# A change to a kernel

A Trainium2 kernel in raw Bass. Each change is traced through the code before it is run; then its result is given, and at the end why.

## The inputs

From the reference program:

~~~python
kernel_name = 'mk_adj_ffn_d1_adj_r2_d91a1e'
~~~

The reference program's inputs, by name, type and shape:

~~~text
x: float32 [1354, 512]
adj: float32 [1354, 1354]
L0_gnn_adj_scaling_factor: float32 []
L0_gnn_weight: float32 [512, 512]
L0_gnn_wgt_alpha: float32 []
L0_gnn_act_alpha: float32 []
L0_gnn_act_alpha2: float32 []
L0_ffn_Wr: float32 [512, 4]
L0_ffn_br: float32 [4]
L0_ffn_ln_g: float32 [4, 512]
L0_ffn_ln_b: float32 [4, 512]
L0_ffn_W_attn: float32 [4, 512, 1536]
L0_ffn_b_attn: float32 [4, 1536]
L0_ffn_W_proj: float32 [4, 512, 512]
L0_ffn_b_proj: float32 [4, 512]
~~~

## The kernel

This version passes the check below. Parts that the changes do not touch are left out, as marked.

~~~python
import concourse.bass as bass
from concourse import mybir
from contextlib import ExitStack
F32 = mybir.dt.float32
F16 = mybir.dt.float16
ALU = mybir.AluOpType
ACT = mybir.ActivationFunctionType
AXX = mybir.AxisListType.X
N, D, E, H = 1354, 512, 4, 16
HD = D // H
P = 128
T = -(-N // P)
TW = [min(P, N - P * t) for t in range(T)]
NP = T * P
QW = 512
NB = -(-N // QW)
BW = [min(QW, N - QW * c) for c in range(NB)]
BT = [list(range(4 * c, min(4 * c + 4, T))) for c in range(NB)]
C = D // P
KC = E * C
G = D // P
HG = P // HD
VW = 2 * HD + 1
NMM = 3 * KC + 1
NBLK = 3 * NB
RING = 4
SR = 7
N_CONSTS = 18
X_LOADS = [(0, T // 2), (T // 2, T - 1)]
LATE = 99512
EPS = 1e-5
MAGIC = 1.5 * 2.0 ** 23
XS = 2.0 ** -10
AS = 2.0 ** 6
MS = 2.0 ** 6
BIG = 2.0 ** 15
SCALE = HD ** -0.5
ROWS = [(c, r) for c in range(NB) for r in BT[0] + (BT[1] if c else []) + (BT[2] if c > 1 else [])]
NR = len(ROWS)
MAXP = [(t, p) for t in range(T) for p in range(t // 4 + 1)]
NM = len(MAXP)
NPC = NM + NB
VSTEPS = NB
PRE = 1
SLOTS = HG * NR
STEPS = PRE + SLOTS + 5
PV_LAG = 3
def row_of(k):
    return k - PRE if 0 <= k - PRE < SLOTS else None
def pieces_of(k):
    if not 0 <= k - PRE < SLOTS:
        return []
    j, s = divmod(k - PRE, NR)
    out = []
    for p in range(NPC):
        at = p * 16 // NM if p < NM else 18 + p - NM
        if at == s:
            out.append((j + 1) * NPC + p)
    return out
def proj_by(k):
    return NBLK * NMM * min(max(k + 1, 0), STEPS - 7) // (STEPS - 7)
def blocks_of(k):
    return [n for n in range(NBLK) if proj_by(k - 1) < NMM * (n + 1) <= proj_by(k)]
TURNS = 2 * T
ITEMS = [("turn", 0, m) for m in range(T)] + [("bias", 0, m) for m in range(T)] \
    + [("expert", e, m) for e in range(E) for m in range(T)]
def items_of(k):
    def by(k):
        at = (TURNS + 2 * (len(ITEMS) - TURNS)) * min(max(k - PRE, 0), SLOTS) // SLOTS
        return min(at, TURNS + (at - TURNS) // 2) if at > TURNS else at
    return range(by(k - 1), by(k))
def max_count(q):
    return q // NPC * NM + min(q % NPC, NM)
def row_count(q):
    return q // NPC * NB + max(q % NPC - NM, 0)
MID_STEPS = T + 7
CHUNKS = NB * KC
MADE_BY = {T: 4, T + 1: 6, T + 2: 8, T + 3: 12, T + 4: 14, T + 5: 16, T + 6: 18}
BEHIND = 2
QUARTERS_AT = {0: (0, 1), 1: (2, 3), 3: (4, 5), 4: (6, 7), 6: (8, 9), 7: (10, 11)}
QUARTERS = 12
EVAC_AT = KC + 6
FIRST_BANKS = ((1, 2, 3), (4, 5, 0))
def chunks_of(s):
    return range(MADE_BY.get(s - 1, 0), MADE_BY[s]) if s in MADE_BY else range(0)
def projected_of(s):
    return range(max(MADE_BY.get(s - 1, 0) - BEHIND, 0), MADE_BY[s] - BEHIND) if s in MADE_BY else range(0)
def root_of(m, q):
    return 2 + (max(2 * m - 1, 0) if q == 0 else min(2 * m + 2, 2 * T - 1))
def gnn_moe_attention(nc, x, adjt, scal, gw, wr, br, lng, lnb, wa, ba, wp, bp, out):
    ctx = ExitStack()
    with ctx:
        def sb(name, shape, dt):
            return ctx.enter_context(nc.sbuf_tensor(name, shape, dt))
        def sem(name):
            return ctx.enter_context(nc.semaphore(name))
# ... lines 97 to 112 left out
        a_parts, _ = carve(a_arena, 0, [2, KC, N], F16)
# ... lines 114 to 120 left out
        score_rows = sb("score_rows", [96, N], F16)
        bias_rows = sb("bias_rows", [96, 3 * D], F16)
        bproj_rows = sb("bproj_rows", [96, D], F16)
# ... lines 124 to 130 left out
        stats = sb("stats", [P, 52], F32)
        tile_stats = sb("tile_stats", [P, SR, 24], F32)
        x_stats = sb("x_stats", [P, 2, T, 2], F32)
# ... lines 134 to 148 left out
        adj_parts, o = carve(late, 0, [2, T, N], F16)
# ... lines 150 to 162 left out
        ADJ_STAGE = 4
        adj_stage, o = carve(a_arena, 0, [ADJ_STAGE, N], F32)
        xqT, o = carve(a_arena, o, [2, C, N], F16)
        xq, o = carve(a_arena, o, [2, 2, D], F16)
        xe, o = carve(a_arena, o, [T, D], F32)
# ... lines 168 to 176 left out
        braw = wstage[:, :, :].rearrange("p a b -> p (a b)")
# ... lines 178 to 181 left out
        def xnT_of(c):
            return xnT_last if c == 2 else xnT[:, c]
        one = stats[:, 50:51]
        sc96 = sb("sc96", [P, 2, 96], F16)
        x1_dram = nc.dram_tensor("x1_scratch", (N, D), F32, kind="Internal").ap()
        ps = ctx.enter_context(nc.psum_tensor("ps", [P, 8, QW], F32))
        def bank16(b):
            return ps[:, b, :].bitcast(F16)
        def turned(bank):
            return bank.rearrange("p (c n) -> p c n", c=C)
        def w_part(i, part, kc):
            return wq_part[:, part, kc, :] if i == 0 else wkv_part[:, part, kc, i - 1, :]
        def first_w(i, part, kc):
            return wq_part[:, part, kc, :] if i == 0 else a_parts[:, part, kc, QW * 2 + P * (i - 1):QW * 2 + P * i]
        consts_loaded = sem("consts_loaded")
        consts_made = sem("consts_made")
        biases_loaded = sem("biases_loaded")
        biases_split = sem("biases_split")
        wraw_loaded = sem("wraw_loaded")
        xe_loaded = [sem(f"xe_loaded{i}") for i in range(3)]
        xe_quantised = sem("xe_quantised")
        xq_hi = sem("xq_hi")
        adj_loaded = [sem(f"adj_loaded{i}") for i in range(ADJ_STAGE)]
        adj_scaled = sem("adj_scaled")
        adj_hi = sem("adj_hi")
        adj_lo = sem("adj_lo")
        dve_link = sem("dve_link")
        var_ready = sem("var_ready")
        rstd_ready = sem("rstd_ready")
# ... lines 211 to 232 left out
        score_rows_ready = sem("score_rows_ready")
# ... lines 234 to 244 left out
        proj_done = sem("proj_done")
        proj_hi = sem("proj_hi")
        proj_lo = sem("proj_lo")
# ... lines 248 to 279 left out
        def _(sp):
            for dst, src in ((s4[:, :], scal), (lnp[:, 0, :], lng), (lnp[:, 1, :], lnb),
                             (br_sb[:, :], br), (wr_sb[:, :, :], wr)):
                sp.dma_start(dst, src).then_inc(consts_loaded, 16)
            sp.dma_start(wraw, gw).then_inc(wraw_loaded, 16)
            for i, (a, b) in enumerate(X_LOADS):
                sp.dma_start(xe[:, a:b, :], x[P * a:P * b, :].rearrange("(t p) d -> p t d", p=P))\
                    .then_inc(xe_loaded[i], 16)
            sp.dma_start(xe[:TW[-1], T - 1, :], x[P * (T - 1):N, :]).then_inc(xe_loaded[2], 16)
            for t in range(ADJ_STAGE):
                sp.dma_start(adj_stage[:TW[t], t, :], adjt[P * t:P * t + TW[t], :]).then_inc(adj_loaded[t], 16)
            for q in range(3):
                sp.dma_start(braw[32 * q:32 * q + E, 0:3 * D], ba).then_inc(biases_loaded, 16)
                sp.dma_start(braw[32 * q:32 * q + E, 3 * D:4 * D], bp).then_inc(biases_loaded, 16)
            for t in range(ADJ_STAGE, T):
                sp.wait_ge(adj_lo, t - ADJ_STAGE + 1)
                sp.dma_start(adj_stage[:TW[t], t % ADJ_STAGE, :], adjt[P * t:P * t + TW[t], :])\
                    .then_inc(adj_loaded[t % ADJ_STAGE], 16)
            for t in range(T):
                if t >= 2:
                    sp.wait_ge(x1_ready, t - 1)
                sp.dma_start(xm[:TW[t], t % 2, :], x[P * t:P * t + TW[t], :]).then_inc(xm_loaded[t % 2], 16)
                if t >= 1:
                    sp.wait_ge(x1_ready, t)
                    sp.dma_start(x1_dram[P * (t - 1):P * t, :], x1t[:, (t - 1) % 2, :])\
                        .then_inc(x1_stored[(t - 1) % 2], 16)
            sp.wait_ge(x1_ready, T)
            sp.dma_start(x1_dram[P * (T - 1):N, :], x1t[:TW[-1], (T - 1) % 2, :])\
                .then_inc(x1_stored[(T - 1) % 2], 16)
            sp.wait_ge(w_split, QUARTERS)
            sp.wait_ge(gnn_done, T)
            sp.dma_start(wkv_part[:, :, :, :, :], a_parts[:, :, :, QW * 2:QW * 2 + 2 * P]
                         .rearrange("p a k (i f) -> p a k i f", i=2)).then_inc(w_moved, 16)
            def load_stack(j):
                for q, (part_q, part_k) in enumerate(((0, 0), (1, 0), (0, 1))):
                    for stack, i, part in ((stack_q, 0, part_q), (stack_k, 1, part_k)):
                        sp.dma_start(stack[32 * q:32 * q + HD, j, 0:N],
                                     flat[HD * j:HD * j + HD, part, i, :]).then_inc(qk_loaded[j], 16)
            for i in range(2):
                sp.wait_ge(x1_stored[i], 16 * len(range(i, T, 2)))
            sp.wait_ge(proj_lo, NBLK)
            for j in range(HG):
                load_stack(j)
            with sp.Fori(0, G - 1) as g:
                sp.wait_ge(proj_lo, g * NBLK + NBLK + 2 * NB)
                for j in range(HG):
                    sp.wait_ge(scores_done, g * SLOTS + (j + 1) * NR)
                    load_stack(j)
            sp.wait_ge(proj_done, G * NBLK)
            sp.dma_start(acc[:, 0:T - 1, :], x1_dram[0:P * (T - 1), :].rearrange("(t p) d -> p t d", p=P))\
                .then_inc(x1_loaded, 16)
            sp.dma_start(acc[:TW[-1], T - 1, :], x1_dram[P * (T - 1):N, :]).then_inc(x1_loaded, 16)
            for t in range(T):
                sp.wait_ge(last_added, E * (t + 1))
                sp.dma_start(out[P * t:P * t + TW[t], :], acc[:TW[t], t, :]).then_inc(out_stored, 16)
            sp.wait_ge(out_stored, 16 * T)
        @block.gpsimd
        def _(pool):
            made = [0]
            def step(ins):
                made[0] += 1
                ins.then_inc(consts_made, 1)
                pool.wait_ge(consts_made, made[0])
            for m in (ident32, ident16, neg_ident, mask):
                step(pool.memset(m[:], 0.0))
# ... lines 345 to 360 left out
            assert made[0] == N_CONSTS
            def inverse_root(n, w, dst, src):
                pool.wait_ge(var_ready, n + 1)
                pool.tensor_tensor(dst, src, stats[:w, 11:12], ALU.pow).then_inc(rstd_ready, 1)
            inverse_root(0, P, stats[:, 10:11], stats[:, 9:10])
            pool.wait_ge(var_ready, 2)
            pool.tensor_tensor(x_stats[:, 1, :, 0], x_stats[:, 0, :, 1], minus_half[:, 0:T], ALU.pow)\
                .then_inc(rstd_ready, 1)
            for t in range(T):
                pool.wait_ge(xq_hi, t + 1)
                if t >= 2:
                    pool.wait_ge(xq_transposed, t - 1)
                pool.tensor_tensor(xq[:TW[t], t % 2, 1], xe[:TW[t], t, :], xq[:TW[t], t % 2, 0],
                                   ALU.subtract).then_inc(xq_ready, 1)
                pool.wait_ge(adj_hi, t + 1)
                pool.tensor_tensor(adj_parts[:TW[t], 1, t, :], adj_stage[:TW[t], t % ADJ_STAGE, :],
                                   adj_parts[:TW[t], 0, t, :], ALU.subtract).then_inc(adj_lo, 1)
            def load_w(s):
                pool.dma_start(wstage[:, :, :], wa[s]).then_inc(w_loaded, 16)
            def split_w(i, s):
                n = QUARTERS + s - 3
                pool.wait_ge(w_loaded, s * 16 + 16)
                dst = [w_part(i, part, slice(0, KC)) for part in range(2)]
                pool.tensor_tensor(dst[0], wstage[:, :, :], one[:, 0:1].unsqueeze(2).to_broadcast([P, KC, P]),
                                   ALU.mult).then_inc(w_hi, 1)
                pool.wait_ge(w_hi, n + 1)
                pool.tensor_tensor(dst[1], wstage[:, :, :], dst[0], ALU.subtract).then_inc(w_split, 1)
            def lo_part(n):
                if n % 2 == 0:
                    c, kc = divmod(n, KC)
                    if n == 2 * KC:
                        pool.wait_ge(w_moved, 16)
                    pool.wait_ge(a_hi_dve, n // 2 + 1)
                    pool.tensor_tensor(a_parts[:, 1, kc, QW * c:QW * c + BW[c]], as_t[:, n % RING, :BW[c]],
                                       a_parts[:, 0, kc, QW * c:QW * c + BW[c]], ALU.subtract).then_inc(a_lo_pool, 1)
            pool.wait_ge(biases_split, 2)
            load_w(0)
            for s in range(MID_STEPS):
                for m, q in ((s, 0), (s - 1, 1)):
                    if 0 <= m < T:
                        inverse_root(root_of(m, q), TW[m], tile_stats[:TW[m], m % SR, 22:23],
                                     tile_stats[:TW[m], m % SR, 21:22])
                for p in QUARTERS_AT.get(s, ()):
                    i, kcs = p // 4, slice(p % 4 * 4, p % 4 * 4 + 4)
                    pool.wait_ge(w_hi, p + 1)
                    pool.tensor_tensor(first_w(i, 1, kcs), wstage[:, kcs, :], first_w(i, 0, kcs),
                                       ALU.subtract).then_inc(w_split, 1)
                    if p % 4 == 3 and i < 2:
                        pool.wait_ge(w_split, p + 1)
# ... lines 410 to 420 left out
            step(pool.memset(v_tiles[:, :, :, 2 * HD:VW], 1.0))
            pool.wait_ge(proj_done, NBLK - 2)
            with pool.Fori(0, G - 1) as g:
                for i in range(3):
                    pool.wait_ge(w_split, g * 3 + QUARTERS + i)
                    load_w(g * 3 + 3 + i)
                    pool.wait_ge(proj_done, g * NBLK + (NB, NBLK - 1, NBLK)[i])
                    split_w(i, g * 3 + 3 + i)
            for q in range(KC // 4):
                pool.wait_ge(w_split if q == 0 else wp_split, QUARTERS + 3 * (G - 1) if q == 0 else q)
                pool.dma_start(wp_stage, wp[:, 4 * q:4 * q + 4, :]).then_inc(wp_loaded, 16)
                pool.wait_ge(wp_loaded, 16 * q + 16)
                if q == 0:
                    pool.wait_ge(proj_done, G * NBLK)
                pool.tensor_tensor(wp_parts[:, 0, 4 * q:4 * q + 4, :], wp_stage,
                                   one[:, 0:1].unsqueeze(2).to_broadcast([P, KC // 4, D]), ALU.mult).then_inc(wp_hi, 1)
                pool.wait_ge(wp_hi, q + 1)
                pool.tensor_tensor(wp_parts[:, 1, 4 * q:4 * q + 4, :], wp_stage,
                                   wp_parts[:, 0, 4 * q:4 * q + 4, :], ALU.subtract).then_inc(wp_split, 1)
        @block.scalar
        def _(act):
            act.wait_ge(gnn_scales, 1)
            for s in range(T + 3):
                if s < T:
                    w = TW[s]
                    act.wait_ge(xe_quantised, s + 1)
                    if s >= 2:
                        act.wait_ge(xq_transposed, s - 1)
                    act.activation(xq[:w, s % 2, 0], xe[:w, s, :], ACT.Copy).then_inc(xq_hi, 1)
                    act.wait_ge(adj_scaled, s + 1)
                    act.activation(adj_parts[:w, 0, s, :], adj_stage[:w, s % ADJ_STAGE, :], ACT.Copy)\
                        .then_inc(adj_hi, 1)
                t = s - 1
                if 0 <= t < T:
                    act.wait_ge(xq_transposed, t + 1)
                    act.activation(xqT[:, :, :, P * t:P * t + TW[t]],
                                   bank16(t % 2).rearrange("p (h c n) -> p h c n", h=2, c=C)[:, :, :, :TW[t]],
                                   ACT.Copy).then_inc(xqT_ready, 1)
                t = s - 3
                if t >= 0:
                    act.wait_ge(sup_done, t + 1)
                    if t >= 2:
                        act.wait_ge(sup_read, t - 1)
                    act.activation(stmp[:TW[t], t % 2], ps[:TW[t], 2 + t % 2, :], ACT.Relu,
                                   scale=stats[:TW[t], 17:18]).then_inc(sup_scaled, 1)
            def transposed(m):
                act.wait_ge(xn_transposed, m + 1)
                act.activation(xnT_of(m // 4)[:, :, P * (m % 4):P * (m % 4) + TW[m]],
                               ps[:, 4, :].rearrange("p (c n) -> p c n", c=C)[:, :, :TW[m]],
                               ACT.Copy).then_inc(xnT_ready, 1)
            def router(m):
                act.wait_ge(logits_ready, m + 1)
                act.activation(tile_stats[:TW[m], m % SR, 8:12], tile_stats[:TW[m], m % SR, 4:8], ACT.Exp,
                               bias=tile_stats[:TW[m], m % SR, 12:13],
                               accum_out=tile_stats[:TW[m], m % SR, 13:14]).then_inc(router_exp, 1)
            def rows(m):
                act.wait_ge(score_transposed, m + 1)
                act.activation(score_rows[:, P * m:P * m + TW[m]],
                               bank16(0)[0:96, 0:TW[m]], ACT.Copy).then_inc(score_rows_ready, 1)
            def hi_part(n):
                c, kc = divmod(n, KC)
                act.wait_ge(as_ready, n + 1)
                act.activation(a_parts[:, 0, kc, QW * c:QW * c + BW[c]], as_t[:, n % RING, :BW[c]],
                               ACT.Copy).then_inc(a_hi_act, 1)
            def expert_input(n):
                c, kc = divmod(n, KC)
                if n == 2 * KC:
                    act.wait_ge(w_moved, 16)
                if n >= RING:
                    act.wait_ge(as_ready, n - RING + 1)
                act.activation(u_t[:, n % RING, :BW[c]], xnT_of(c)[:, kc % C, :BW[c]], ACT.Identity,
                               scale=lnp[:, 0, kc:kc + 1], bias=lnp[:, 1, kc:kc + 1]).then_inc(u_ready, 1)
                if n % 2 == 0 and n >= 2:
                    hi_part(n - 1)
            def proj_evac(g, n, bank, first=False):
                i, c = divmod(n, NB)
                if i < 2 and not first:
                    for j in range(HG):
                        act.wait_ge(qk_loaded[j], g * 96)
                act.activation(flat[:, 0, i, QW * c:QW * c + BW[c]], ps[:, bank, :BW[c]],
                               ACT.Copy).then_inc(proj_hi, 1)
# ... lines 502 to 519 left out
            def first_evac(c):
                for i in range(3):
                    act.wait_ge(proj_done, 3 * c + i + 1)
                    proj_evac(0, NB * i + c, FIRST_BANKS[c % 2][i], first=True)
# ... lines 524 to 532 left out
            def max_row(g, q):
                j, p = divmod(q, NPC)
                if p >= NM:
                    c = p - NM
                    act.wait_ge(piece_done, g * HG * NPC + q + 1)
                    act.activation(stack_q[96:97, j % HG, QW * c:QW * c + BW[c]],
                                   ps[0:1, 4 + q % 2, :BW[c]], ACT.Copy).then_inc(max_row_written, 1)
            for q in range(NPC):
                max_row(0, q)
            def group(g, with_next):
                for k in range(STEPS):
# ... lines 544 to 561 left out
                    R = row_of(k)
# ... lines 563 to 578 left out
                    if with_next:
                        for n in blocks_of(k):
                            act.wait_ge(proj_done, g * NBLK + NBLK + n + 1)
                            proj_evac(g + 1, n, n % 2)
                    L = row_of(k - PV_LAG - 1)
                    if L is not None and (L % NR == NR - 1 or ROWS[L % NR][0] != ROWS[L % NR + 1][0]):
                        B = L // NR * NB + ROWS[L % NR][0]
# ... lines 586 to 598 left out
            for m in range(T):
                act.wait_ge(last_turned, m + 1)
                act.activation(ctxT[:, 0, C - 1, P * m:P * m + TW[m]], ps[:, m % 2, :TW[m]],
                               ACT.Copy).then_inc(last_hi, 1)
        @block.vector
        def _(dve):
            links = [0]
            def link(ins):
                links[0] += 1
                ins.then_inc(dve_link, 1)
                dve.wait_ge(dve_link, links[0])
            def inverse_root(n, ins):
                ins.then_inc(var_ready, 1)
                dve.wait_ge(rstd_ready, n + 1)
            V = nc.vector
            dve.wait_ge(consts_loaded, 16 * 5)
            dve.wait_ge(consts_made, N_CONSTS)
            link(V.reciprocal(stats[:, 20:24], s4[:, 0:4]))
            link(V.tensor_scalar(stats[:, 20:21], stats[:, 20:21], AS, None, ALU.mult))
            link(V.tensor_scalar(stats[:, 16:17], s4[:, 2:3], 1.0 / 15.0, 1.0 / XS, ALU.mult, ALU.mult))
            link(V.tensor_scalar(stats[:, 17:18], s4[:, 1:2], 1.0 / 7.0, None, ALU.mult))
            link(V.tensor_tensor(stats[:, 17:18], stats[:, 17:18], stats[:, 16:17], ALU.mult))
            link(V.tensor_scalar(stats[:, 18:19], s4[:, 3:4], 1.0 / 15.0, 1.0 / AS, ALU.mult, ALU.mult))
            V.tensor_scalar(stats[:, 18:19], stats[:, 18:19], s4[:, 0:1], None, ALU.mult).then_inc(gnn_scales, 1)
            for t in range(T):
                if t in [a for a, _ in X_LOADS] + [T - 1]:
                    i = 2 if t == T - 1 else [a for a, _ in X_LOADS].index(t)
                    dve.wait_ge(xe_loaded[i], 16)
                w, st = TW[t], tile_stats[:TW[t], t % SR, :]
                if t >= 1:
                    dve.wait_ge(dve_link, links[0])
                ins = V.bn_stats(st[:, 0:6], xe[:w, t, :])
                link(ins)
                link(V.bn_aggr(x_stats[:w, 0, t, :], st[:, 0:6]))
            x_var = V.tensor_scalar(x_stats[:, 0, :, 1], x_stats[:, 0, :, 1], EPS, None, ALU.add)
            link(x_var)
            dve.wait_ge(wraw_loaded, 16)
            for c in range(C):
                ins = V.bn_stats(stats[:, 24 + 6 * c:30 + 6 * c], wraw[:, D * c:D * c + D])
            link(ins)
            link(V.bn_aggr(stats[:, 0:2], stats[:, 24:24 + 6 * C]))
            V.tensor_copy(stats[:, 2:4], stats[:, 0:2]).then_inc(wstat_in, 1)
            dve.wait_ge(wstat_out, 1)
            link(V.tensor_scalar(stats[:, 4:6], ps[:, 4, 0:2], 1.0 / P, None, ALU.mult))
            link(V.tensor_tensor(stats[:, 6:7], stats[:, 0:1], stats[:, 4:5], ALU.subtract))
            V.tensor_tensor(stats[:, 8:9], stats[:, 6:7], stats[:, 6:7], ALU.mult).then_inc(wstat_in, 1)
            dve.wait_ge(wstat_out, 2)
            link(V.tensor_scalar(stats[:, 9:10], ps[:, 5, 0:1], 1.0 / P, stats[:, 5:6], ALU.mult, ALU.add))
            V.tensor_scalar(stats[:, 9:10], stats[:, 9:10], float(D * D) / (D * D - 1), None,
                            ALU.mult).then_inc(var_ready, 1)
            inverse_root(1, V.tensor_copy(x_stats[:, 1, :, 1], x_stats[:, 0, :, 1]))
            link(V.tensor_scalar(wtmp, wraw, stats[:, 4:5], stats[:, 10:11], ALU.subtract, ALU.mult))
            link(V.tensor_scalar(wraw, wtmp, stats[:, 21:22], 1.0, ALU.mult, ALU.min))
            link(V.tensor_scalar(wtmp, wraw, -1.0, 7.0, ALU.max, ALU.mult))
            V.tensor_scalar(wint.rearrange("p c n -> p (c n)"), wtmp, MAGIC, MAGIC, ALU.add,
                            ALU.subtract).then_inc(wint_ready, 1)
            dve.wait_ge(biases_loaded, 16 * 6)
            for rows_, at, n in ((bias_rows, 0, 3 * D), (bproj_rows, 3 * D, D)):
                for q in range(3):
                    p0, p1 = 32 * q, 32 * q + E
                    link(V.tensor_copy(rows_[p0:p1, 0:n], braw[p0:p1, at:at + n]))
                V.tensor_tensor(rows_[64:64 + E, 0:n], braw[64:64 + E, at:at + n], rows_[64:64 + E, 0:n],
                                ALU.subtract).then_inc(biases_split, 1)
            def quantise_x(t):
                w = TW[t]
                link(V.tensor_scalar(xtmp[:w, 0], xe[:w, t, :], x_stats[:w, 0, t, 0:1], x_stats[:w, 1, t, 0:1],
                                     ALU.subtract, ALU.mult))
                link(V.tensor_scalar(xtmp[:w, 1], xtmp[:w, 0], stats[:w, 22:23], 1.0, ALU.mult, ALU.min))
                link(V.tensor_scalar(xtmp[:w, 0], xtmp[:w, 1], 15.0, MAGIC, ALU.mult, ALU.add))
                V.tensor_scalar(xe[:w, t, :], xtmp[:w, 0], MAGIC, XS, ALU.subtract, ALU.mult)\
                    .then_inc(xe_quantised, 1)
            def scale_adj(t):
                dve.wait_ge(adj_loaded[t % ADJ_STAGE], 16 * (t // ADJ_STAGE + 1))
                V.tensor_scalar(adj_stage[:TW[t], t % ADJ_STAGE, :], adj_stage[:TW[t], t % ADJ_STAGE, :],
                                stats[:TW[t], 20:21], None, ALU.mult).then_inc(adj_scaled, 1)
            def quantise_support(t):
                w = TW[t]
                dve.wait_ge(sup_scaled, t + 1)
                V.tensor_scalar(stmp[:w, t % 2], stmp[:w, t % 2], stats[:w, 23:24], 1.0, ALU.mult,
                                ALU.min).then_inc(dve_link, 1)
                links[0] += 1
                dve.wait_ge(dve_link, links[0])
                link(V.tensor_scalar(stmp[:w, t % 2], stmp[:w, t % 2], 15.0, MAGIC, ALU.mult, ALU.add))
                V.tensor_scalar(sup_q[:w, t, :], stmp[:w, t % 2], MAGIC, None, ALU.subtract).then_inc(sup_read, 1)
            for s in range(T + 4):
                if s < T:
                    if s >= 1:
                        dve.wait_ge(xe_quantised, s)
                    quantise_x(s)
                    scale_adj(s)
                if s >= 4:
                    quantise_support(s - 4)
            dve.wait_ge(wstat_out, 3)
            link(V.tensor_copy(stats[:, 12:16], ps[:, 6, 0:E]))
            def residual(m):
# ... lines 694 to 699 left out
                V.scalar_tensor_tensor(out=x1, in0=ps[:w, 2 + m % 2, :], scalar=stats[:w, 18:19],
                                       in1=xm[:w, m % 2, :], op0=ALU.mult, op1=ALU.add).then_inc(x1_ready, 1)
                dve.wait_ge(x1_ready, m + 1)
                link(V.bn_stats(st[:, 14:20], x1))
                link(V.bn_aggr(st[:, 20:22], st[:, 14:20]))
                V.tensor_scalar(st[:, 21:22], st[:, 21:22], EPS, None, ALU.add).then_inc(var_ready, 1)
            def layernorm(m):
                w, st = TW[m], tile_stats[:TW[m], m % SR, :]
                dve.wait_ge(rstd_ready, root_of(m, 0) + 1)
                if m >= 1:
                    dve.wait_ge(xn_ready, m)
                link(V.tensor_scalar(y_t[:w], x1t[:w, m % 2, :], st[:, 20:21], st[:, 22:23], ALU.subtract, ALU.mult))
                link(V.bn_stats(st[:, 14:20], y_t[:w]))
                link(V.bn_aggr(st[:, 20:22], st[:, 14:20]))
                V.tensor_scalar(st[:, 21:22], st[:, 21:22], EPS, None, ALU.add).then_inc(var_ready, 1)
            def layernorm_again(m):
                w, st = TW[m], tile_stats[:TW[m], m % SR, :]
                dve.wait_ge(rstd_ready, root_of(m, 1) + 1)
                if m >= 1:
                    dve.wait_ge(xn_transposed, m)
                V.tensor_scalar(xn_t[:w], y_t[:w], st[:, 20:21], st[:, 22:23], ALU.subtract,
                                ALU.mult).then_inc(xn_ready, 1)
                V.tensor_tensor(st[:, 23:24], st[:, 21:22], st[:, 22:23], ALU.mult)
                link(V.scalar_tensor_tensor(out=st[:, 0:4], in0=stats[:w, 12:16], scalar=st[:, 20:21],
                                            in1=br_sb[:w, :], op0=ALU.mult, op1=ALU.add))
            def logits(m):
                w, st = TW[m], tile_stats[:TW[m], m % SR, :]
                dve.wait_ge(logits_done, m + 1)
                link(V.scalar_tensor_tensor(out=st[:, 4:8], in0=ps[:w, 5, 0:E], scalar=st[:, 23:24],
                                            in1=st[:, 0:4], op0=ALU.mult, op1=ALU.add))
                V.tensor_reduce(out=st[:, 12:13], in_=st[:, 4:8], axis=AXX, op=ALU.max,
                                negate=True).then_inc(logits_ready, 1)
            def router(m):
                w, st = TW[m], tile_stats[:TW[m], m % SR, :]
                dve.wait_ge(router_exp, m + 1)
                link(V.reciprocal(st[:, 19:20], st[:, 13:14]))
                link(V.tensor_scalar(score[:w, m, :], st[:, 8:12], st[:, 19:20], None, ALU.mult))
                if m >= 2:
                    dve.wait_ge(score_transposed, m - 1)
                V.tensor_copy(sc96[:w, m % 2, 64:64 + E], score[:w, m, :])
                link(V.tensor_copy(sc96[:w, m % 2, 0:E], score[:w, m, :]))
                V.tensor_tensor(sc96[:w, m % 2, 32:32 + E], score[:w, m, :], sc96[:w, m % 2, 0:E],
                                ALU.subtract).then_inc(score_ready, 1)
            def lo_part(n):
                c, kc = divmod(n, KC)
                dve.wait_ge(a_hi_act, n // 2 + 1)
                V.tensor_tensor(a_parts[:, 1, kc, QW * c:QW * c + BW[c]], as_t[:, n % RING, :BW[c]],
                                a_parts[:, 0, kc, QW * c:QW * c + BW[c]], ALU.subtract).then_inc(a_lo_dve, 1)
# ... lines 748 to 765 left out
            def proj_evac(g, n, bank):
                i, c = divmod(n, NB)
                V.tensor_tensor(flat[:, 1, i, QW * c:QW * c + BW[c]], ps[:, bank, :BW[c]],
                                flat[:, 0, i, QW * c:QW * c + BW[c]], ALU.subtract).then_inc(proj_lo, 1)
# ... lines 770 to 782 left out
            def first_evac(c):
                for i in range(3):
                    dve.wait_ge(proj_hi, 3 * c + i + 1)
                    proj_evac(0, NB * i + c, FIRST_BANKS[c % 2][i])
# ... lines 787 to 838 left out
            def group(g, with_next):
                for k in range(STEPS):
# ... lines 841 to 855 left out
                    L = row_of(k)
# ... lines 857 to 867 left out
                    L = row_of(k - PV_LAG - 2)
                    if L is not None and (L % NR == NR - 1 or ROWS[L % NR][0] != ROWS[L % NR + 1][0]):
                        B = L // NR * NB + ROWS[L % NR][0]
# ... lines 871 to 896 left out
            def split_last(m):
                dve.wait_ge(last_hi, m + 1)
                V.tensor_tensor(ctxT[:, 1, C - 1, P * m:P * m + TW[m]], ps[:, m % 2, :TW[m]],
                                ctxT[:, 0, C - 1, P * m:P * m + TW[m]], ALU.subtract).then_inc(last_lo, 1)
# ... lines 901 to 915 left out
        def _(pe):
# ... lines 917 to 951 left out
            def aggregate(m):
                w = TW[m]
                if m < 2:
                    pe.wait_ge(sup_scaled, T)
                else:
                    pe.wait_ge(x1_ready, m - 1)
                for t in range(T):
                    if m == 0:
                        pe.wait_ge(adj_lo, t + 1)
                        pe.wait_ge(sup_read, t + 1)
                    for part in range(2):
                        ins = mm(ps[:w, 2 + m % 2, :], adj_parts[:TW[t], part, t, P * m:P * m + w],
                                 sup_q[:TW[t], t, :], start=(t == 0 and part == 0),
                                 stop=(t == T - 1 and part == 1))
                ins.then_inc(gnn_done, 1)
            def transpose_xn(m):
                w = TW[m]
                pe.wait_ge(xn_ready, m + 1)
                if m >= 1:
                    pe.wait_ge(xnT_ready, m)
                for c in range(C):
                    ins = pe.transpose(ps[:, 4, P * c:P * c + w], xn_t[:w, P * c:P * c + P], ident32[:w, :w])
                ins.then_inc(xn_transposed, 1)
            def router_logits(m):
                w = TW[m]
                pe.wait_ge(xnT_ready, m + 1)
                if m >= 1:
                    pe.wait_ge(logits_ready, m)
                for c in range(C):
                    ins = mm(ps[:w, 5, 0:E], xnT_of(m // 4)[:, c, P * (m % 4):P * (m % 4) + w], wr_sb[:, c, :],
                             start=(c == 0), stop=(c == C - 1))
                ins.then_inc(logits_done, 1)
            def transpose_score(m):
                w = TW[m]
                pe.wait_ge(score_ready, m + 1)
                if m >= 1:
                    pe.wait_ge(score_rows_ready, m)
                pe.transpose(bank16(0)[0:96, 0:w], sc96[:w, m % 2, :], ident16[:w, :w])\
                    .then_inc(score_transposed, 1)
            def spread_score(x):
                c, e = divmod(x, E)
                if e == 0:
                    pe.wait_ge(score_ready, BT[c][-1] + 1)
                if x >= 2:
                    pe.wait_ge(as_ready, C * (x - 1))
                for m in BT[c]:
                    w = TW[m]
                    ins = mm(ps[:, 6 + e % 2, P * (m % 4):P * (m % 4) + w],
                             score[:w, m, e:e + 1].to_broadcast([w, P]), ident32[:w, :w],
                             start=True, stop=True)
                ins.then_inc(score_spread, 1)
            def first_project(n):
                c, kc = divmod(n, KC)
                if n % C == 0 and n // C + 1 < E * NB:
                    spread_score(n // C + 1)
                if n == 0:
                    pe.wait_ge(w_split, QUARTERS)
                    pe.wait_ge(biases_split, 2)
                if n == KC:
                    pe.wait_ge(w_moved, 16)
                    pe.wait_ge(xnT_ready, T)
                    pe.wait_ge(logits_ready, T)
                    pe.wait_ge(score_rows_ready, T)
                if n == 2 * KC:
                    pe.wait_ge(proj_lo, 3)
                pe.wait_ge(a_lo_dve if n % 2 else a_lo_pool, n // 2 + 1)
                for i in range(3):
                    dst = ps[:, FIRST_BANKS[c % 2][i], :BW[c]]
                    for q, (part_w, part_a) in enumerate(((0, 0), (0, 1), (1, 0))):
                        mm(dst, (w_part if c else first_w)(i, part_w, kc), a_parts[:, part_a, kc, QW * c:QW * c + BW[c]],
                           start=(kc == 0 and q == 0), stop=False)
                    if kc == KC - 1:
                        if i == 0:
                            pe.wait_ge(score_rows_ready, BT[c][-1] + 1)
                        mm(dst, bias_rows[0:96, P * i:P * i + P], score_rows[0:96, QW * c:QW * c + BW[c]],
                           start=False, stop=True).then_inc(proj_done, 1)
            for s in range(MID_STEPS):
                if s < T:
                    aggregate(s)
# ... lines 1031 to 1039 left out
                    first_project(n)
            for n in range(MADE_BY[MID_STEPS - 1] - BEHIND, CHUNKS):
                first_project(n)
            def project(n, mi, bank, bias_at):
                i, c = divmod(n, NB)
                dst = ps[:, bank, :BW[c]]
                if mi < 3 * KC:
                    kc, (part_w, part_a) = mi // 3, ((0, 0), (0, 1), (1, 0))[mi % 3]
                    return mm(dst, w_part(i, part_w, kc), a_parts[:, part_a, kc, QW * c:QW * c + BW[c]],
                              start=(mi == 0), stop=False)
                return mm(dst, bias_rows[0:96, bass.ds(bias_at, P)], score_rows[0:96, QW * c:QW * c + BW[c]],
                          start=False, stop=True).then_inc(proj_done, 1)
            def expert_product(e, m, bank, chunks):
                w = TW[m]
                for c in chunks:
                    for q, (part_c, part_w) in enumerate(((0, 0), (1, 0), (0, 1))):
                        ins = mm(ps[:w, bank, :], ctxT[:, part_c, c, P * m:P * m + w],
                                 wp_parts[:, part_w, e * C + c, :],
                                 start=(c == chunks[0] and q == 0), stop=(c == chunks[-1] and q == 2))
                return ins
# ... lines 1060 to 1112 left out
            def group(g, with_next):
                for k in range(STEPS):
# ... lines 1115 to 1126 left out
                    R = row_of(k)
# ... lines 1128 to 1156 left out
                    L = row_of(k - PV_LAG)
                    if L is not None:
                        j, (c, r) = L // NR, ROWS[L % NR]
                        q0, kw = max(QW * c, P * r), TW[r]
                        B = j * NB + c
# ... lines 1162 to 1180 left out
            def transpose_last(m):
                w = TW[m]
                pe.wait_ge(ctx_written, G * HG * NB - NB + m // 4 + 1)
                if m >= 2:
                    pe.wait_ge(last_lo, m - 1)
                pe.transpose(ps[:, m % 2, 0:w], ctx_t[:w, m, P * (C - 1):P * C], ident32[:w, :w])\
                    .then_inc(last_turned, 1)
# ... lines 1188 to 1198 left out
def kernel(**inputs):
# ... lines 1200 to 1206 left out
    ba = get["L0_ffn_b_attn"].reshape(E, 3, G, P)
# ... lines 1208 to 1223 left out
    for name, a in arrays.items():
        a = np.ascontiguousarray(a)
        fed[f"in_{name}"] = a
        args.append(nc.dram_tensor(f"in_{name}", a.shape, mybir.dt.from_np(a.dtype), kind="ExternalInput").ap())
    args.append(nc.dram_tensor("out_0", (N, D), F32, kind="ExternalOutput").ap())
# ... lines 1229 to 1231 left out
~~~

## The check

Each version is built for the chip and then run in the instruction-level simulator with its race detector on. The run must end, and the outputs must be finite and agree with the reference within bounds. A version can fail by a data race, a semaphore race, a deadlock, NaN or inf, wrong values, a read of memory that it has not written, or a refusal by the build. The simulator fills memory that was never written with NaN and refuses most reads of bytes that still belong to an earlier tile.

## Change 1, to the kernel above

~~~diff
--- before.py
+++ after.py
@@ -196,6 +196,7 @@
         consts_loaded = sem("consts_loaded")
         consts_made = sem("consts_made")
         biases_loaded = sem("biases_loaded")
+        biases_hi = sem("biases_hi")
         biases_split = sem("biases_split")
         wraw_loaded = sem("wraw_loaded")
         xe_loaded = [sem(f"xe_loaded{i}") for i in range(3)]
@@ -288,9 +289,6 @@
             sp.dma_start(xe[:TW[-1], T - 1, :], x[P * (T - 1):N, :]).then_inc(xe_loaded[2], 16)
             for t in range(ADJ_STAGE):
                 sp.dma_start(adj_stage[:TW[t], t, :], adjt[P * t:P * t + TW[t], :]).then_inc(adj_loaded[t], 16)
-            for q in range(3):
-                sp.dma_start(braw[32 * q:32 * q + E, 0:3 * D], ba).then_inc(biases_loaded, 16)
-                sp.dma_start(braw[32 * q:32 * q + E, 3 * D:4 * D], bp).then_inc(biases_loaded, 16)
             for t in range(ADJ_STAGE, T):
                 sp.wait_ge(adj_lo, t - ADJ_STAGE + 1)
                 sp.dma_start(adj_stage[:TW[t], t % ADJ_STAGE, :], adjt[P * t:P * t + TW[t], :])\
@@ -317,7 +315,7 @@
                                      flat[HD * j:HD * j + HD, part, i, :]).then_inc(qk_loaded[j], 16)
             for i in range(2):
                 sp.wait_ge(x1_stored[i], 16 * len(range(i, T, 2)))
-            sp.wait_ge(proj_lo, NBLK)
+            sp.wait_ge(proj_lo, NBLK - 1)
             for j in range(HG):
                 load_stack(j)
             with sp.Fori(0, G - 1) as g:
@@ -362,7 +360,21 @@
             def inverse_root(n, w, dst, src):
                 pool.wait_ge(var_ready, n + 1)
                 pool.tensor_tensor(dst, src, stats[:w, 11:12], ALU.pow).then_inc(rstd_ready, 1)
+            def bias_lo(rows_, at, n):
+                pool.tensor_tensor(rows_[64:64 + E, 0:n], braw[64:64 + E, at:at + n], rows_[64:64 + E, 0:n],
+                                   ALU.subtract).then_inc(biases_split, 1)
+            def adj_part(t):
+                w = TW[t]
+                pool.wait_ge(adj_hi, t + 1)
+                pool.tensor_tensor(adj_parts[:w, 1, t, :], adj_stage[:w, t % ADJ_STAGE, :], adj_parts[:w, 0, t, :],
+                                   ALU.subtract).then_inc(adj_lo, 1)
+            pool.wait_ge(biases_hi, 2)
+            bias_lo(bias_rows, 0, 3 * D)
+            bias_lo(bproj_rows, 3 * D, D)
+            pool.wait_ge(biases_split, 2)
+            adj_part(0)
             inverse_root(0, P, stats[:, 10:11], stats[:, 9:10])
+            adj_part(1)
             pool.wait_ge(var_ready, 2)
             pool.tensor_tensor(x_stats[:, 1, :, 0], x_stats[:, 0, :, 1], minus_half[:, 0:T], ALU.pow)\
                 .then_inc(rstd_ready, 1)
@@ -372,9 +384,8 @@
                     pool.wait_ge(xq_transposed, t - 1)
                 pool.tensor_tensor(xq[:TW[t], t % 2, 1], xe[:TW[t], t, :], xq[:TW[t], t % 2, 0],
                                    ALU.subtract).then_inc(xq_ready, 1)
-                pool.wait_ge(adj_hi, t + 1)
-                pool.tensor_tensor(adj_parts[:TW[t], 1, t, :], adj_stage[:TW[t], t % ADJ_STAGE, :],
-                                   adj_parts[:TW[t], 0, t, :], ALU.subtract).then_inc(adj_lo, 1)
+                if t + 2 < T:
+                    adj_part(t + 2)
             def load_w(s):
                 pool.dma_start(wstage[:, :, :], wa[s]).then_inc(w_loaded, 16)
             def split_w(i, s):
@@ -394,6 +405,7 @@
                     pool.tensor_tensor(a_parts[:, 1, kc, QW * c:QW * c + BW[c]], as_t[:, n % RING, :BW[c]],
                                        a_parts[:, 0, kc, QW * c:QW * c + BW[c]], ALU.subtract).then_inc(a_lo_pool, 1)
             pool.wait_ge(biases_split, 2)
+            pool.wait_ge(biases_hi, 6)
             load_w(0)
             for s in range(MID_STEPS):
                 for m, q in ((s, 0), (s - 1, 1)):
@@ -439,7 +451,26 @@
                                    wp_parts[:, 0, 4 * q:4 * q + 4, :], ALU.subtract).then_inc(wp_split, 1)
         @block.scalar
         def _(act):
+            for q in range(3):
+                act.dma_start(braw[32 * q:32 * q + E, 0:3 * D], ba).then_inc(biases_loaded, 16)
+                act.dma_start(braw[32 * q:32 * q + E, 3 * D:4 * D], bp).then_inc(biases_loaded, 16)
+            act.wait_ge(consts_made, N_CONSTS)
+            act.wait_ge(biases_loaded, 16 * 6)
+            for q in (2, 0, 1):
+                p0, p1 = 32 * q, 32 * q + E
+                for rows_, at, n in ((bias_rows, 0, 3 * D), (bproj_rows, 3 * D, D)):
+                    act.activation(rows_[p0:p1, 0:n], braw[p0:p1, at:at + n], ACT.Copy).then_inc(biases_hi, 1)
+            def adj_part(t):
+                w = TW[t]
+                act.wait_ge(adj_loaded[t % ADJ_STAGE], 16 * (t // ADJ_STAGE + 1))
+                act.activation(adj_stage[:w, t % ADJ_STAGE, :], adj_stage[:w, t % ADJ_STAGE, :], ACT.Copy,
+                               scale=stats[:w, 20:21]).then_inc(adj_scaled, 1)
+                act.wait_ge(adj_scaled, t + 1)
+                act.activation(adj_parts[:w, 0, t, :], adj_stage[:w, t % ADJ_STAGE, :],
+                               ACT.Copy).then_inc(adj_hi, 1)
             act.wait_ge(gnn_scales, 1)
+            for t in range(ADJ_STAGE):
+                adj_part(t)
             for s in range(T + 3):
                 if s < T:
                     w = TW[s]
@@ -447,15 +478,14 @@
                     if s >= 2:
                         act.wait_ge(xq_transposed, s - 1)
                     act.activation(xq[:w, s % 2, 0], xe[:w, s, :], ACT.Copy).then_inc(xq_hi, 1)
-                    act.wait_ge(adj_scaled, s + 1)
-                    act.activation(adj_parts[:w, 0, s, :], adj_stage[:w, s % ADJ_STAGE, :], ACT.Copy)\
-                        .then_inc(adj_hi, 1)
                 t = s - 1
                 if 0 <= t < T:
                     act.wait_ge(xq_transposed, t + 1)
                     act.activation(xqT[:, :, :, P * t:P * t + TW[t]],
                                    bank16(t % 2).rearrange("p (h c n) -> p h c n", h=2, c=C)[:, :, :, :TW[t]],
                                    ACT.Copy).then_inc(xqT_ready, 1)
+                if s + ADJ_STAGE < T:
+                    adj_part(s + ADJ_STAGE)
                 t = s - 3
                 if t >= 0:
                     act.wait_ge(sup_done, t + 1)
@@ -607,9 +637,6 @@
                 links[0] += 1
                 ins.then_inc(dve_link, 1)
                 dve.wait_ge(dve_link, links[0])
-            def inverse_root(n, ins):
-                ins.then_inc(var_ready, 1)
-                dve.wait_ge(rstd_ready, n + 1)
             V = nc.vector
             dve.wait_ge(consts_loaded, 16 * 5)
             dve.wait_ge(consts_made, N_CONSTS)
@@ -620,45 +647,39 @@
             link(V.tensor_tensor(stats[:, 17:18], stats[:, 17:18], stats[:, 16:17], ALU.mult))
             link(V.tensor_scalar(stats[:, 18:19], s4[:, 3:4], 1.0 / 15.0, 1.0 / AS, ALU.mult, ALU.mult))
             V.tensor_scalar(stats[:, 18:19], stats[:, 18:19], s4[:, 0:1], None, ALU.mult).then_inc(gnn_scales, 1)
-            for t in range(T):
-                if t in [a for a, _ in X_LOADS] + [T - 1]:
-                    i = 2 if t == T - 1 else [a for a, _ in X_LOADS].index(t)
-                    dve.wait_ge(xe_loaded[i], 16)
-                w, st = TW[t], tile_stats[:TW[t], t % SR, :]
-                if t >= 1:
-                    dve.wait_ge(dve_link, links[0])
-                ins = V.bn_stats(st[:, 0:6], xe[:w, t, :])
-                link(ins)
-                link(V.bn_aggr(x_stats[:w, 0, t, :], st[:, 0:6]))
-            x_var = V.tensor_scalar(x_stats[:, 0, :, 1], x_stats[:, 0, :, 1], EPS, None, ALU.add)
-            link(x_var)
+            def x_means(tiles):
+                for t in tiles:
+                    if t in [a for a, _ in X_LOADS] + [T - 1]:
+                        i = 2 if t == T - 1 else [a for a, _ in X_LOADS].index(t)
+                        dve.wait_ge(xe_loaded[i], 16)
+                    w, st = TW[t], tile_stats[:TW[t], t % SR, :]
+                    link(V.bn_stats(st[:, 0:6], xe[:w, t, :]))
+                    link(V.bn_aggr(x_stats[:w, 0, t, :], st[:, 0:6]))
             dve.wait_ge(wraw_loaded, 16)
             for c in range(C):
                 ins = V.bn_stats(stats[:, 24 + 6 * c:30 + 6 * c], wraw[:, D * c:D * c + D])
             link(ins)
             link(V.bn_aggr(stats[:, 0:2], stats[:, 24:24 + 6 * C]))
             V.tensor_copy(stats[:, 2:4], stats[:, 0:2]).then_inc(wstat_in, 1)
+            x_means(range(0, 2))
             dve.wait_ge(wstat_out, 1)
             link(V.tensor_scalar(stats[:, 4:6], ps[:, 4, 0:2], 1.0 / P, None, ALU.mult))
             link(V.tensor_tensor(stats[:, 6:7], stats[:, 0:1], stats[:, 4:5], ALU.subtract))
             V.tensor_tensor(stats[:, 8:9], stats[:, 6:7], stats[:, 6:7], ALU.mult).then_inc(wstat_in, 1)
+            x_means(range(2, 4))
             dve.wait_ge(wstat_out, 2)
             link(V.tensor_scalar(stats[:, 9:10], ps[:, 5, 0:1], 1.0 / P, stats[:, 5:6], ALU.mult, ALU.add))
             V.tensor_scalar(stats[:, 9:10], stats[:, 9:10], float(D * D) / (D * D - 1), None,
                             ALU.mult).then_inc(var_ready, 1)
-            inverse_root(1, V.tensor_copy(x_stats[:, 1, :, 1], x_stats[:, 0, :, 1]))
+            x_means(range(4, T))
+            V.tensor_scalar(x_stats[:, 0, :, 1], x_stats[:, 0, :, 1], EPS, None, ALU.add).then_inc(var_ready, 1)
+            dve.wait_ge(rstd_ready, 1)
             link(V.tensor_scalar(wtmp, wraw, stats[:, 4:5], stats[:, 10:11], ALU.subtract, ALU.mult))
             link(V.tensor_scalar(wraw, wtmp, stats[:, 21:22], 1.0, ALU.mult, ALU.min))
             link(V.tensor_scalar(wtmp, wraw, -1.0, 7.0, ALU.max, ALU.mult))
             V.tensor_scalar(wint.rearrange("p c n -> p (c n)"), wtmp, MAGIC, MAGIC, ALU.add,
                             ALU.subtract).then_inc(wint_ready, 1)
-            dve.wait_ge(biases_loaded, 16 * 6)
-            for rows_, at, n in ((bias_rows, 0, 3 * D), (bproj_rows, 3 * D, D)):
-                for q in range(3):
-                    p0, p1 = 32 * q, 32 * q + E
-                    link(V.tensor_copy(rows_[p0:p1, 0:n], braw[p0:p1, at:at + n]))
-                V.tensor_tensor(rows_[64:64 + E, 0:n], braw[64:64 + E, at:at + n], rows_[64:64 + E, 0:n],
-                                ALU.subtract).then_inc(biases_split, 1)
+            dve.wait_ge(rstd_ready, 2)
             def quantise_x(t):
                 w = TW[t]
                 link(V.tensor_scalar(xtmp[:w, 0], xe[:w, t, :], x_stats[:w, 0, t, 0:1], x_stats[:w, 1, t, 0:1],
@@ -667,10 +688,6 @@
                 link(V.tensor_scalar(xtmp[:w, 0], xtmp[:w, 1], 15.0, MAGIC, ALU.mult, ALU.add))
                 V.tensor_scalar(xe[:w, t, :], xtmp[:w, 0], MAGIC, XS, ALU.subtract, ALU.mult)\
                     .then_inc(xe_quantised, 1)
-            def scale_adj(t):
-                dve.wait_ge(adj_loaded[t % ADJ_STAGE], 16 * (t // ADJ_STAGE + 1))
-                V.tensor_scalar(adj_stage[:TW[t], t % ADJ_STAGE, :], adj_stage[:TW[t], t % ADJ_STAGE, :],
-                                stats[:TW[t], 20:21], None, ALU.mult).then_inc(adj_scaled, 1)
             def quantise_support(t):
                 w = TW[t]
                 dve.wait_ge(sup_scaled, t + 1)
@@ -685,7 +702,6 @@
                     if s >= 1:
                         dve.wait_ge(xe_quantised, s)
                     quantise_x(s)
-                    scale_adj(s)
                 if s >= 4:
                     quantise_support(s - 4)
             dve.wait_ge(wstat_out, 3)
@@ -1000,6 +1016,15 @@
                              score[:w, m, e:e + 1].to_broadcast([w, P]), ident32[:w, :w],
                              start=True, stop=True)
                 ins.then_inc(score_spread, 1)
+            def first_product(c, kc, i):
+                dst = ps[:, FIRST_BANKS[c % 2][i], :BW[c]]
+                for q, (part_w, part_a) in enumerate(((0, 0), (0, 1), (1, 0))):
+                    mm(dst, (w_part if c else first_w)(i, part_w, kc), a_parts[:, part_a, kc, QW * c:QW * c + BW[c]],
+                       start=(kc == 0 and q == 0), stop=False)
+                if kc == KC - 1:
+                    pe.wait_ge(score_rows_ready, BT[c][-1] + 1)
+                    mm(dst, bias_rows[0:96, P * i:P * i + P], score_rows[0:96, QW * c:QW * c + BW[c]],
+                       start=False, stop=True).then_inc(proj_done, 1)
             def first_project(n):
                 c, kc = divmod(n, KC)
                 if n % C == 0 and n // C + 1 < E * NB:
@@ -1015,16 +1040,8 @@
                 if n == 2 * KC:
                     pe.wait_ge(proj_lo, 3)
                 pe.wait_ge(a_lo_dve if n % 2 else a_lo_pool, n // 2 + 1)
-                for i in range(3):
-                    dst = ps[:, FIRST_BANKS[c % 2][i], :BW[c]]
-                    for q, (part_w, part_a) in enumerate(((0, 0), (0, 1), (1, 0))):
-                        mm(dst, (w_part if c else first_w)(i, part_w, kc), a_parts[:, part_a, kc, QW * c:QW * c + BW[c]],
-                           start=(kc == 0 and q == 0), stop=False)
-                    if kc == KC - 1:
-                        if i == 0:
-                            pe.wait_ge(score_rows_ready, BT[c][-1] + 1)
-                        mm(dst, bias_rows[0:96, P * i:P * i + P], score_rows[0:96, QW * c:QW * c + BW[c]],
-                           start=False, stop=True).then_inc(proj_done, 1)
+                for i in range(2 if c == NB - 1 else 3):
+                    first_product(c, kc, i)
             for s in range(MID_STEPS):
                 if s < T:
                     aggregate(s)
@@ -1040,6 +1057,8 @@
                     first_project(n)
             for n in range(MADE_BY[MID_STEPS - 1] - BEHIND, CHUNKS):
                 first_project(n)
+            for kc in range(KC):
+                first_product(NB - 1, kc, 2)
             def project(n, mi, bank, bias_at):
                 i, c = divmod(n, NB)
                 dst = ps[:, bank, :BW[c]]
~~~

### Trace

1. Hunks in order.
- New semaphore `biases_hi`.
- SP drops six `braw` loads; its stack wait falls from `NBLK` to `NBLK - 1`.
- Pool gains `bias_lo` and `adj_part`, placed around `inverse_root(0, ...)`. Its loop runs the adjacency residual two tiles ahead, and `biases_hi >= 6` is added before `load_w(0)`.
- ACT issues the bias DMAs, writes `bias_rows`/`bproj_rows`, and scales `adj_stage` in place.
- DVE loses the bias work, `scale_adj` and an `x_stats[:, 1, :, 1]` copy. Its statistics are interleaved with the `wstat` exchange.
- PE moves block i=2 of chunk 2 (bank 3) after all other first products.

2. Numbers: T=11, last tile 74 rows, NB=3, BW=512, 512, 330, KC=16, NBLK=9, ADJ_STAGE=4.

3. Bias path, writes. The rows appear to be zeroed among Pool's constants (partly left out), and ACT waits `consts_made, N_CONSTS` first. It then waits `biases_loaded, 96`, which is six full DMA counts, so no partial count can pass. ACT is a legal HWDGE issuer. `braw` is a view of `wstage`. The old SP loads had no wait in front of them either, so the earlier issue drops no printed order.

4. Does Pool read the row-64 high parts too soon? ACT's order is q=2 first, both row buffers, giving counts 1 and 2. Pool waits `biases_hi, 2`. All increments come from ACT, a strict FIFO, so count 2 means exactly those two writes.

5. Can PE use rows 0 and 32 before ACT writes them? `biases_split` 2 no longer implies q=0 and q=1. PE also waits `w_split, QUARTERS` at n=0, and Pool raises `w_split` only past `pool.wait_ge(biases_hi, 6)`. The chain covers all six copies, and the same line protects `braw` from `load_w(0)`.

6. DVE used to write `wtmp` and `xtmp` around the bias copies on one queue. If scratch shared the `braw` bytes (those carves are left out), would order be lost? `wtmp` is written after `rstd_ready` 1. Pool raises that after `biases_split` 2 and after `adj_part(0)`, which waits `adj_hi` 1; ACT raises `adj_hi` behind all its bias reads. Order holds either way.

7. Adjacency on ACT. `wait_ge(adj_loaded[t % 4], 16 * (t // 4 + 1))`, scale in place with `scale=stats[:w, 20:21]`, own wait `adj_scaled, t + 1`, then the fp16 copy. The scale column is linked on DVE before `gnn_scales`, which ACT waits for. ScalarE accepts a per-partition scale on SBUF operands. The product is the same as DVE's. The read-after-write on one engine is closed by the `adj_scaled` wait.

8. Slot reuse: SP loads t=4 after `adj_lo` 1, t=10 after `adj_lo` 7. `adj_lo` t+1 follows `adj_hi` t+1, so both readers are finished.

9. `adj_parts` is now written before x is quantised. It is carved from `late` at 0. Its 2·11·1354·2 = 59,576 bytes would conflict only with early scratch in the same bytes; those carves are left out, and no printed line puts `wraw` or `wtmp` there. This stays a small unknown.

10. Deadlock by hand, start. ACT does parts 0–3 needing only SP loads and `gnn_scales`. Pool does part 0, root 0, part 1, root 1. DVE reaches `var_ready` 1 and 2 without waiting for Pool, then waits `rstd_ready` 1 and 2. No cycle appears.

11. Loop. ACT s=0: `xe_quantised` 1, then part 4 needs `adj_lo` 1, already made. Middle s=3: part 7 needs `adj_lo` 4, made by Pool at t=1 after `xq_hi` 2 and `adj_hi` 4. ACT at s=3 waits `xq_transposed` 3 first, which needs Pool t=2; Pool t=1 lies before it. Last s=6: part 10 needs `adj_lo` 7, Pool t=5 − 1 = 4. Pool at t=8 takes part 10 needing `adj_hi` 11, from ACT s=6. T=11 parts are made on both sides: 4+7 and 2+9. DVE's support step waits on ACT steps already enabled.

12. Statistics. x_means covers 0–1, 2–3, 4–10; t=0, 5, 10 carry the three load waits. `tile_stats` slot 0 is reused at t=7 after a linked `bn_aggr`. The EPS addition follows the last link. `var_ready` totals 2, matching `root_of` starting at 2. The deleted copy wrote `x_stats[:, 1, :, 1]`, while `quantise_x` reads index 0 there; no printed reader remains. Each increment comes from one in-order engine, so `>= 1` has one meaning.

13. PE. For c=2 the loop runs i=0,1 and then `first_product(NB - 1, kc, 2)` for 16 kc. All `a_lo` waits precede it in PE order, and `w_moved` and `proj_lo, 3` came earlier. Bank 3 has its own group: start at kc=0, q=0, stop at the bias product. `proj_done` still counts c=2 as 7, 8, 9 for i=0,1,2, matching `3 * c + i + 1`.

14. Do Pool's weight overwrites still follow their readers? q weights wait for 7 (`NBLK - 2`), k weights for 8, v weights for 9. The delayed v block reads only `wkv_part[..., 1]`, guarded by 9.

15. SP at `proj_lo` 8: DVE's order is c0 i0–2, c1 i0–2, c2 i0, i1. `load_stack` reads `flat` with i 0 and 1 only, all complete at 8. The pending write is i=2, disjoint. The stacks coexist with `a_parts`, the weights and the rows in later groups, so these cannot share bytes.

16. Does anything lean on `qk_loaded` implying v evacuation? Possible: PE's next bank 3 write, or its v reads, in left-out lines. ACT runs `max_row(0, q)` behind its first evacuations. The row maxima need DVE work that should sit behind DVE's `first_evac(2)`, in unseen lines. If scores wait for max rows, bank 3 has been read. PE's piece stage writes banks 4 and 5 as read by `max_row`; their c=1 contents are freed by `proj_lo` 5, below 8.

17. Forecast: no printed fault was found. The riskiest new access is `load_stack` running before the v block is split; `sp.wait_ge(proj_lo, NBLK - 1)` closes it, since the eighth count is the last k chunk. For the bias rows, `pool.wait_ge(biases_hi, 6)` closes. What remains is a race through unseen group lines or carves. The version is expected to pass.

Verdict before the run: it passes the check (chance of passing: 84 in 100).

### Result

The version passed the check.

## Why change 1 passed

A near version failed with a data race:

~~~text
RaceCondition: Serialization hazard (Pool instruction with Q7 core 0 reading SBUF partitions 64-79 then Pool instruction with Q7 core 4 reading SBUF partitions 64-79): the earlier instruction is Pool instruction #25 and engine Pool is only synchronized with Pool instructions through #23 when the current instruction issues; two Q7 cores both reading, or both writing, the same 16 SBUF partitions at the same time can corrupt data and hang the Pool engine (seen on trn2 hardware). Make the Pool engine wait for the earlier instruction's completion before it issues the current one.
Earlier instruction:
[cut]
~~~

From that version to this one:

~~~diff
--- before.py
+++ after.py
@@ -372,4 +372,5 @@
             bias_lo(bias_rows, 0, 3 * D)
             bias_lo(bproj_rows, 3 * D, D)
+            pool.wait_ge(biases_split, 2)
             adj_part(0)
             inverse_root(0, P, stats[:, 10:11], stats[:, 9:10])
~~~

The easiest place to break is Pool's new bias work. `bias_lo` starts at partition 64 (`rows_[64:64 + E, 0:n]`), while `adj_part(0)` right behind it starts at partition 0 and covers 128 rows. Q7 cores are counted from an operand's start partition. Core 0 therefore serves partitions 64-79 in `bias_lo`, and core 4 serves them in `adj_part(0)`. The Trainium skill's GPSIMD page says consecutive Pool instructions are no barrier between the cores.

`adj_part(0)` waits only on `adj_hi`, which ACT raises without waiting for the bias residuals. It therefore says nothing about whether the two `bias_lo` instructions have completed. The line that does is `pool.wait_ge(biases_split, 2)`, since each `bias_lo` raises that semaphore by one on completion.

The near version differs only by lacking that line. Its message gives core 0 and then core 4 reading partitions 64-79, with instruction #25 earlier and Pool synchronized only through #23. The pair is likely the second `bias_lo` and `adj_part(0)`. The rule against two cores reading the same 16 partitions comes from the message. The two `bias_lo` calls both start at 64, so each core keeps its partitions between them. The pass shows that the checker is satisfied; this version on a chip is not run.

The trace in hindsight. The forecast was right, but its reasons missed the real risk. Step 6 came nearest: it noted that Pool's root follows `biases_split` 2, yet used this only for scratch order. No step compared start partition 64 with start partition 0, and step 17 named `load_stack` as riskiest.

Step 10 is false in "without waiting for Pool": DVE first executes `dve.wait_ge(consts_made, N_CONSTS)`, 18 increments raised by Pool. Its "needing only SP loads and `gnn_scales`" is also short: ACT first waits for `consts_made` and for its own bias loads in `biases_loaded`. Neither makes a cycle, because Pool raises the 18 increments before its first new wait and ACT issues the bias loads before its first wait.

The other counts hold on recount: 59,576 bytes, parts 4+7 and 2+9, and the eighth `proj_lo` being the second block of chunk 2. Steps 9 and 16 rested on left-out carves or group lines. The passing run reports no fault from them in the simulator.

To carry over. When work at a nonzero start partition moves onto Pool, check the next Pool instruction's start partition: if different Q7 cores then touch the same 16 partitions, a wait on the earlier instruction's completion must stand between them.
